# A change to a kernel

A Trainium2 kernel in Tile. Each change is traced through the code before it is run; then its result is given, and at the end why.

## The reference

~~~python
import numpy as np
import jax
import jax.numpy as jnp
def _softmax(x, axis=-1):
    return jax.nn.softmax(x, axis=axis)
def _gelu(x):
    return jax.nn.gelu(x, approximate=True)
def _silu(x):
    return jax.nn.silu(x)
def _sigmoid(x):
    return jax.nn.sigmoid(x)
def _layernorm(x, axis=-1, eps=1e-05):
    m = jnp.mean(x, axis=axis, keepdims=True)
    v = jnp.var(x, axis=axis, keepdims=True)
    return (x - m) / jnp.sqrt(v + eps)
def _scatter_add(tgt, idx, src, axis=0):
    return tgt.at[idx].add(src)
def _segment_sum(src, seg, n):
    return jax.ops.segment_sum(src, seg, n)
kernel_name = 'mk_xattn_ffn_d1_seqx_r8_828e6c'
def setup_inputs(seed: int=0):
    np.random.seed(seed)
    _w = jnp.asarray
    def _rec_inputs():
        import jax
        import jax.numpy as jnp
        _rk = jax.random.key(seed)
        x = 7.22e-05 + 1 * jax.random.normal(jax.random.fold_in(_rk, 1), (64, 128, 128), jnp.float32)
        _lenS = 128 - jax.random.randint(jax.random.fold_in(_rk, 7), (64,), 0, max(1, 128 // 4) + 1, jnp.int32)
        _lenS2 = 77 - jax.random.randint(jax.random.fold_in(_rk, 8), (64,), 0, max(1, 77 // 4) + 1, jnp.int32)
        _ctx_768P = jax.random.normal(jax.random.fold_in(_rk, 11), (64, 16, 96), jnp.float32)
        _ctx_768c = jax.random.dirichlet(jax.random.fold_in(_rk, 511), 0.3 * jnp.ones((16,), jnp.float32), (64, 77))
        _ctx_768t = jnp.einsum('bsk,bkd->bsd', _ctx_768c, _ctx_768P)
        _ctx_768t = _ctx_768t * jax.lax.rsqrt(jnp.mean(jnp.square(_ctx_768t)) + 1e-12) * 0.953939
        ctx_768 = 2.09791e-05 + 1.00001 * (_ctx_768t + 0.3 * jax.random.normal(jax.random.fold_in(_rk, 611), (64, 77, 96), jnp.float32))
        return (x, ctx_768)
    x, ctx_768 = _rec_inputs()
    def _L0_xattn_setup():
        import jax, jax.numpy as jnp
        import numpy as np
        NUM_HEADS = 16
        key = jax.random.key(seed)
        ks = jax.random.split(key, 8)
        dim, cond_dim = (128, 96)
        B, N, condN = (4, 256, 128)
        s = lambda k, shp, fan: jax.random.normal(k, shp, dtype=jnp.float32) * fan ** (-0.5)
        return {'x': jax.random.normal(ks[0], (B, N, dim), dtype=jnp.float32), 'cond': jax.random.normal(ks[1], (B, condN, cond_dim), dtype=jnp.float32), 'q_w': s(ks[2], (dim, dim), dim), 'q_b': jnp.zeros((dim,), jnp.float32), 'kv_w': s(ks[3], (cond_dim, 2 * dim), cond_dim), 'kv_b': jnp.zeros((2 * dim,), jnp.float32), 'proj_w': s(ks[4], (dim, dim), dim), 'proj_b': jnp.zeros((dim,), jnp.float32)}
    _L0_xattn_all = _L0_xattn_setup()
    _L0_xattn_in = {k: v for k, v in _L0_xattn_all.items() if k in ('q_w', 'q_b', 'kv_w', 'kv_b', 'proj_w', 'proj_b')}
    del _L0_xattn_all
    def _L0_ffn_setup():
        import jax, jax.numpy as jnp
        import numpy as np
        E = 8
        K = 2
        D = 128
        H = 4 * D
        EPS = 1e-05
        TEMP = 1.5
        key = jax.random.key(seed)
        ks = jax.random.split(key, 6)
        B, T = (2, 256)
        x = jax.random.normal(ks[0], (B, T, D), dtype=jnp.float32)
        gamma = jnp.ones((D,), dtype=jnp.float32)
        beta = jnp.zeros((D,), dtype=jnp.float32)
        router_w = jax.random.normal(ks[1], (E, D), dtype=jnp.float32) * 0.02
        W1 = jax.random.normal(ks[2], (E, D, H), dtype=jnp.float32) * 0.02
        W2 = jax.random.normal(ks[3], (E, H, D), dtype=jnp.float32) * 0.02
        return {'x': x, 'gamma': gamma, 'beta': beta, 'router_w': router_w, 'W1': W1, 'W2': W2}
    _L0_ffn_all = _L0_ffn_setup()
    _L0_ffn_in = {k: v for k, v in _L0_ffn_all.items() if k in ('gamma', 'beta', 'router_w', 'W1', 'W2')}
    del _L0_ffn_all
    return {'x': x, 'ctx_768': ctx_768, 'L0_xattn_q_w': _L0_xattn_in['q_w'], 'L0_xattn_q_b': _L0_xattn_in['q_b'], 'L0_xattn_kv_w': _L0_xattn_in['kv_w'], 'L0_xattn_kv_b': _L0_xattn_in['kv_b'], 'L0_xattn_proj_w': _L0_xattn_in['proj_w'], 'L0_xattn_proj_b': _L0_xattn_in['proj_b'], 'L0_ffn_gamma': _L0_ffn_in['gamma'], 'L0_ffn_beta': _L0_ffn_in['beta'], 'L0_ffn_router_w': _L0_ffn_in['router_w'], 'L0_ffn_W1': _L0_ffn_in['W1'], 'L0_ffn_W2': _L0_ffn_in['W2']}
def reference(x, ctx_768, L0_xattn_q_w, L0_xattn_q_b, L0_xattn_kv_w, L0_xattn_kv_b, L0_xattn_proj_w, L0_xattn_proj_b, L0_ffn_gamma, L0_ffn_beta, L0_ffn_router_w, L0_ffn_W1, L0_ffn_W2):
    import jax
    import jax.numpy as jnp
    def _L0_xattn_ref(x, cond, q_w, q_b, kv_w, kv_b, proj_w, proj_b):
        import jax, jax.numpy as jnp
        import numpy as np
        NUM_HEADS = 16
        B, N, C = x.shape
        condN = cond.shape[1]
        H = NUM_HEADS
        hd = C // H
        scale = hd ** (-0.5)
        q = (x @ q_w + q_b).reshape(B, N, H, hd).transpose(0, 2, 1, 3)
        kv = (cond @ kv_w + kv_b).reshape(B, condN, 2, H, hd)
        k = kv[:, :, 0].transpose(0, 2, 1, 3)
        v = kv[:, :, 1].transpose(0, 2, 1, 3)
        attn = jnp.einsum('bhnd,bhmd->bhnm', q * scale, k)
        attn = jax.nn.softmax(attn, axis=-1)
        out = jnp.einsum('bhnm,bhmd->bhnd', attn, v)
        out = out.transpose(0, 2, 1, 3).reshape(B, N, C)
        return out @ proj_w + proj_b
    def _L0_ffn_ref(x, gamma, beta, router_w, W1, W2):
        import jax, jax.numpy as jnp
        import numpy as np
        E = 8
        K = 2
        D = 128
        H = 4 * D
        EPS = 1e-05
        TEMP = 1.5
        res = x
        mu = jnp.mean(x, axis=-1, keepdims=True)
        var = jnp.mean(jnp.square(x - mu), axis=-1, keepdims=True)
        xn = (x - mu) * jax.lax.rsqrt(var + EPS) * gamma + beta
        logits = jnp.einsum('btd,ed->bte', xn, router_w)
        probs = jax.nn.softmax(logits / TEMP, axis=-1)
        w, idx = jax.lax.top_k(probs, K)
        wdense = jnp.sum(jax.nn.one_hot(idx, E, dtype=w.dtype) * w[..., None], axis=-2)
        h = jax.nn.silu(jnp.einsum('btd,edf->betf', xn, W1))
        y = jnp.einsum('betf,efd->betd', h, W2)
        out = jnp.einsum('bte,betd->btd', wdense, y)
        return out + res
    x = x + _L0_xattn_ref(_layernorm(x, axis=-1), ctx_768, L0_xattn_q_w, L0_xattn_q_b, L0_xattn_kv_w, L0_xattn_kv_b, L0_xattn_proj_w, L0_xattn_proj_b)
    x = x + _L0_ffn_ref(_layernorm(x, axis=-1), L0_ffn_gamma, L0_ffn_beta, L0_ffn_router_w, L0_ffn_W1, L0_ffn_W2)
    return x
_drawn_inputs = setup_inputs
def setup_inputs(seed=0):
    import zlib
    import numpy as np
    out = dict(_drawn_inputs(seed))
    spreads = {'L0_xattn_q_b': (0.0, 0.347),
     'L0_xattn_kv_b': (0.0, 0.1),
     'L0_xattn_proj_b': (0.0, 0.1),
     'L0_ffn_gamma': (1.0, 0.6),
     'L0_ffn_beta': (0.0, 0.8)}
    factors = {'L0_ffn_router_w': 8.0, 'L0_ffn_W1': 8.0, 'L0_ffn_W2': 8.0}
    for name, (base, spread) in spreads.items():
        noise = np.random.default_rng([zlib.crc32(name.encode()), seed]).standard_normal(out[name].shape)
        drawn = base * np.exp(spread * noise) if base else spread * noise
        out[name] = jnp.asarray(drawn.astype(out[name].dtype))
    for name, factor in factors.items():
        out[name] = (out[name] * factor).astype(out[name].dtype)
    return out
~~~

## The kernel

This version passes the check below. Parts that the changes do not touch are left out, as marked.

~~~python
from contextlib import ExitStack
import concourse.bass as bass
import concourse.tile as tile
from concourse import bass_utils, mybir
from concourse._compat import with_exitstack
from concourse.masks import make_identity, make_upper_triangular
F32 = mybir.dt.float32
F16 = mybir.dt.float16
I32 = mybir.dt.int32
AF = mybir.ActivationFunctionType
ALU = mybir.AluOpType
AX = mybir.AxisListType
PSUM = bass.MemoryType.PSUM
P = 128
NB = 64
NK = 77
NH = 16
HD = 8
CD = 96
NE = 8
HF = 512
G = 4
# ... lines 23 to 33 stand in the diff
def merge(*streams):
    order = [(t, n, f) for n, s in enumerate(streams) for t, f in s]
    order.sort(key=lambda o: (o[0], o[1]))
    for _, _, f in order:
        f()
def over(lo, hi, steps):
    n = len(steps)
    return [(lo + (hi - lo) * (i + 0.5) / n, f) for i, f in enumerate(steps)]
@with_exitstack
def kernel_body(ctx, tc, x, cond, q_w, q_b, kv_w, kv_b, proj_w, proj_b, gamma, beta, router_w, W1, W2, out):
    nc = tc.nc
    scale = float(HD) ** -0.5
    cp = ctx.enter_context(tc.tile_pool(name="const", bufs=1))
    p1 = ctx.enter_context(tc.tile_pool(name="p1", bufs=1))
    p2 = ctx.enter_context(tc.tile_pool(name="p2", bufs=2))
    p3 = ctx.enter_context(tc.tile_pool(name="p3", bufs=3))
    pools = {}
    for tag, n in [(t, n) for t, n in PS.items() if n]:
        pools[tag] = ctx.enter_context(tc.tile_pool(name=f"ps_{tag}", bufs=n, space=PSUM))
    def psum(use, shape, dt, name):
        tag = USE[use]
        return pools[tag].tile(shape, dt, tag=tag, name=name)
    xbt = x.rearrange("b p d -> p b d")
    cbt = cond.rearrange("b p d -> p b d")
    obt = out.rearrange("b p d -> p b d")
    ident = cp.tile([P, P], F32, name="ident")
    make_identity(nc, ident)
    ident16 = cp.tile([P, P], F16, name="ident16")
    nc.vector.tensor_copy(ident16, ident)
    tri = cp.tile([P, P], F16, name="tri")
    make_upper_triangular(nc, tri, val=1.0, diag=False)
    ones16 = cp.tile([P, P], F16, name="ones16")
    nc.vector.memset(ones16, 1.0)
    one1 = cp.tile([1, 1], F32, name="one1")
    nc.vector.memset(one1, 1.0)
    nhalf = cp.tile([P, 1], F32, name="nhalf")
    nc.vector.memset(nhalf, -0.5)
    onesb = cp.tile([P, 4, 32], F32, name="onesb")
# ... lines 72 to 81 stand in the diff
        nc.scalar.dma_start(out=t, in_=src)
        return t
    def brow(src, n, name):
        t = cp.tile([P, n], F32, name=name)
        nc.scalar.dma_start(out=t, in_=src.unsqueeze(0).broadcast_to([P, n]))
        return t
    wq = load([P, P], q_w, "wq")
    wkv = cp.tile([P, 2 * P], F32, name="wkv")
    nc.vector.memset(wkv[CD:P], 0.0)
    nc.scalar.dma_start(out=wkv[0:CD], in_=kv_w)
    nc.scalar.dma_start(out=wkv[CD : CD + 1], in_=kv_b.unsqueeze(0))
    wp = load([P, P], proj_w, "wp")
    qbr = load([1, P], q_b.unsqueeze(0), "qbr")
    rw = load([NE, P], router_w, "rw")
# ... lines 96 to 98 left out
    bps = psum("x", [P, 512], F32, "bps")
    nc.tensor.matmul(bps[:, 0:1], lhsT=qbr, rhs=one1, start=True, stop=True)
    qb = cp.tile([P, 1], F32, name="qb")
    nc.vector.tensor_copy(qb, bps[:, 0:1])
    mskc = cp.tile([P, 1], F32, name="mskc")
    nc.gpsimd.memset(mskc, 0.0)
    for h in range(NH):
        nc.gpsimd.affine_select(
            out=mskc, in_=mskc, compare_op=ALU.not_equal, fill=-1.0, base=-HD * h, pattern=[[0, 1]], channel_multiplier=1
        )
    kbds, qss = [], []
    for n in range(3):
        kbd = cp.tile([P, 4, 4, G * NK], F16, name=f"kbd{n}")
        nc.gpsimd.memset(kbd, 0.0)
        kbds.append(kbd)
        qss.append(cp.tile([P, 4, G * P], F16, name=f"qs{n}"))
    qt = cp.tile([P, 4, G * P], F16, name="qt")
    nc.vector.memset(qt[:, 3, :], 0.0)
    kt = cp.tile([P, 4, G * NK], F16, name="kt")
    nc.vector.tensor_copy(kt[:, 3, :], mskc.broadcast_to([P, G * NK]))
    qds = [nc.dram_tensor(f"q_rows_{n}", (P, 4, G * P), F16).ap() for n in range(2)]
    kds = [nc.dram_tensor(f"k_rows_{n}", (P, 4, G * NK), F16).ap() for n in range(2)]
    rps = psum("x", [P, 512], F32, "rps")
    nc.tensor.transpose(rps[:, 0:NE], rw, ident[0:NE, 0:NE])
    rwt = cp.tile([P, NE], F32, name="rwt")
    nc.vector.tensor_scalar(rwt, rps[:, 0:NE], WS, None, ALU.mult)
# ... lines 125 to 146 stand in the diff
        nc.gpsimd.memset(v, 0.0)
        vpads.append(v)
    pts, cts = [], []
    for i in range(NPT):
        t = cp.tile([P, 4, 4, P], F32, name=f"pt{i}")
        nc.gpsimd.memset(t[64:P], 0.0)
        pts.append(t)
    for i in range(3):
        t = cp.tile([P, G * NK], F32, name=f"ct{i}")
        nc.vector.memset(t[CD:P], 0.0)
        nc.vector.memset(t[CD : CD + 1], 1.0)
        cts.append(t)
    fr = {}
    def front(k):
        d = fr[k] = {}
        b0 = k * G
        def s_load():
            d["x"] = p2.tile([P, G, P], F32, tag="x", name=f"x_{k}")
            nc.sync.dma_start(out=d["x"], in_=xbt[:, b0 : b0 + G, :])
            d["c"] = p2.tile([NK, G, CD], F32, tag="c", name=f"c_{k}")
            nc.sync.dma_start(out=d["c"], in_=cbt[:, b0 : b0 + G, :])
        def s_ctx():
            ps = psum("x", [P, 512], F32, f"cps_{k}")
            for b in range(G):
                nc.tensor.transpose(ps[0:CD, b * NK : (b + 1) * NK], d["c"][:, b, :], ident[0:NK, 0:NK])
            d["ct"] = cts[k % 3]
            nc.scalar.copy(d["ct"][0:CD], ps[0:CD, 0 : G * NK])
# ... lines 174 to 190 left out
        def s_xt():
            ps = psum("x", [P, 512], F32, f"xps_{k}")
            for b in range(G):
                nc.tensor.transpose(ps[:, b * P : (b + 1) * P], d["xn"][:, b, :], ident)
            d["xt"] = p2.tile([P, G * P], F32, tag="xt", name=f"xt_{k}")
# ... lines 196 to 202 left out
        def s_q():
            t, dr = qt, qds[k % 2]
            ps = psum("x", [P, 512], F32, f"qps_{k}")
            nc.tensor.matmul(ps, lhsT=wq, rhs=d["xt"], start=True, stop=True)
# ... lines 207 to 211 left out
        def s_k():
            t, dr = kt, kds[k % 2]
            ps = psum("x", [P, 512], F32, f"kps_{k}")
# ... lines 215 to 224 left out
        def s_v():
            ps = psum("x", [P, 512], F32, f"vps_{k}")
# ... lines 227 to 234 left out
        def s_max(b, g):
            ps = psum("s", [P, 512], F32, f"sps_{k}_{b}_{g}")
            nc.tensor.matmul(
                ps[:, 0 : 4 * NK],
# ... lines 239 to 243 left out
            nc.vector.tensor_reduce(
                d["m"][:, :, g, b], ps[:, 0 : 4 * NK].rearrange("p (i c) -> p i c", c=NK), AX.X, ALU.max
            )
        def s_mt():
            ps = psum("x", [64, P], F16, f"mps_{k}")
            nc.tensor.transpose(ps, d["m"].rearrange("p i g b -> p (i g b)"), ident16)
            mt = p2.tile([64, P], F16, tag="mt", name=f"mt_{k}")
            nc.scalar.copy(mt, ps)
            for i in range(4):
                r = 32 * i + 3
                nc.sync.dma_start(
                    out=d["qs"][r : r + 1].rearrange("o g (b n) -> o (g b) n", n=P), in_=mt[16 * i : 16 * i + 16, :]
                )
        return dict(
            load=[s_load],
            ln=[s_ln],
            qkv=[s_xt, s_ctx, s_k, s_q],
            v=[s_v],
# ... lines 262 to 275 stand in the diff
            d = fr[k]
# ... lines 277 to 284 stand in the diff
            for g in range(4):
                nc.tensor.matmul(
                    ps[:, g, :],
                    lhsT=d["ks"][:, g, i, b * NK : (b + 1) * NK],
                    rhs=d["qs"][:, g, b * P : (b + 1) * P],
                    start=True,
                    stop=True,
                )
            nc.scalar.activation(e["pt", b][0:NK, i], ps, AF.Exp, scale=scale)
        def s_av(b):
            d = fr[k]
            ps = psum("av", [P, 2, P], F32, f"av_{k}_{b}")
            pt = e["pt", b]
            for w in range(2):
                for i in range(4):
                    for j in range(4):
                        nc.tensor.matmul(
                            ps[32 * j : 32 * j + 32, w, :],
# ... lines 303 to 309 left out
            rd = p2.tile([P, P], F32, tag="rd", name=f"rd_{k}_{b}")
            nc.vector.reciprocal(rd, ps[:, 0, :])
            e["ot", b] = p2.tile([P, P], F32, tag="ot", name=f"ot_{k}_{b}")
            nc.vector.tensor_tensor(e["ot", b], ps[:, 1, :], rd, ALU.mult)
        def s_pp(b):
            d = fr[k]
            pp = psum("pp", [P, 512], F32, f"pp_{k}_{b}")
            nc.tensor.matmul(pp[:, 0:P], lhsT=e["ot", b], rhs=wp, start=True, stop=True)
            nc.vector.tensor_tensor(e["x1"][:, b, :], pp[:, 0:P], d["xb"][:, b, :], ALU.add)
            nc.vector.bn_stats(e["st"][:, b, :], e["x1"][:, b, :])
        def s_ln():
            mv = p2.tile([P, G, 2], F32, tag="mv1", name=f"mv1_{k}")
            for b in range(G):
                nc.vector.bn_aggr(mv[:, b, :], e["st"][:, b, :])
            r = p2.tile([P, 6, G], F32, tag="r1", name=f"r1_{k}")
            nb_ = nhalf.broadcast_to([P, G])
            V = nc.vector
            mu, va = mv[:, :, 0], mv[:, :, 1]
            V.tensor_scalar(r[:, 2, :], va, EPS, None, ALU.add)
            with tc.high_priority(HP):
                nc.gpsimd.tensor_tensor(r[:, 0, :], r[:, 2, :], nb_, ALU.pow)
            V.tensor_tensor(r[:, 3, :], r[:, 0, :], va, ALU.mult)
            V.tensor_tensor(r[:, 3, :], r[:, 3, :], r[:, 0, :], ALU.mult)
            V.tensor_scalar(r[:, 3, :], r[:, 3, :], EPS, None, ALU.add)
            with tc.high_priority(HP):
                nc.gpsimd.tensor_tensor(r[:, 1, :], r[:, 3, :], nb_, ALU.pow)
            V.tensor_scalar(r[:, 2, :], r[:, 0, :], 1.0, None, ALU.add)
            V.scalar_tensor_tensor(r[:, 3, :], mu, -1.0, r[:, 0, :], ALU.mult, ALU.mult)
            V.tensor_tensor(r[:, 4, :], r[:, 0, :], r[:, 1, :], ALU.mult)
# ... lines 339 to 345 stand in the diff
            for b in range(G):
                x1 = e["x1"][:, b, :]
                nc.scalar.activation(
                    base[:, b, :], x1, AF.Identity, bias=r[:, 3, b : b + 1], scale=r[:, 2, b : b + 1]
                )
            with tc.high_priority(HP):
                nc.gpsimd.tensor_tensor(xf, xf, gab.unsqueeze(1).broadcast_to([P, G, P]), ALU.mult)
            with tc.high_priority(HP):
                nc.gpsimd.tensor_tensor(xf, xf, beb.unsqueeze(1).broadcast_to([P, G, P]), ALU.add)
# ... lines 355 to 361 stand in the diff
                    nc.tensor.transpose(ps[:, b, a, :], xs[:, b, a, :], ident16)
            xt = p2.tile([P, G, 2, P], F16, tag="xft", name=f"xft_{k}")
            nc.scalar.copy(xt, ps)
            pl = psum("f", [P, 512], F32, f"lgp_{k}")
            for b in range(G):
                o = pl[:, b * NE : (b + 1) * NE]
# ... lines 368 to 580 stand in the diff
    def put(lo, hi, fs):
        steps.append(over(lo, hi, fs))
    for k in range(NG):
        f, b_ = fronts[k], backs[k]
        s_ = float(k)
        put(s_ + AT["load"], s_ + AT["load"] + 0.1, f["load"])
        put(s_ + AT["ln"], s_ + AT["ln"] + 0.1, f["ln"])
        put(s_ + AT["qkv"], s_ + AT["qkv"] + 0.3, f["qkv"])
        put(s_ + AT["v"], s_ + AT["v"] + 0.1, f["v"])
        put(s_ + AT["mx"], s_ + AT["mx2"], f["mx"])
        put(s_ + AT["mt"], s_ + AT["mt"] + 0.05, f["mt"])
        put(s_ + AT["ln1"], s_ + AT["ln1"] + 0.1, b_["ln"])
        put(s_ + AT["lg"], s_ + AT["lg"], b_["lg"])
    for n in range(NB + 2):
        at = []
        for q in range(4):
            if n < NB:
                at.append(lambda n=n, q=q: backs[n // G]["st"](n % G, q))
            if q == 1 and 0 < n <= NB:
                at.append(lambda n=n: backs[(n - 1) // G]["av"]((n - 1) % G))
# ... lines 601 to 621 stand in the diff
    "ctx_768",
    "L0_xattn_q_w",
    "L0_xattn_q_b",
    "L0_xattn_kv_w",
    "L0_xattn_kv_b",
    "L0_xattn_proj_w",
    "L0_xattn_proj_b",
    "L0_ffn_gamma",
# ... lines 630 to 634 left out
_OUTS = [((NB, P, P), "float32")]
def kernel(**inputs):
# ... lines 637 to 643 left out
    for name in _INS:
        a = _np.ascontiguousarray(inputs[name])
        arrays[f"in_{name}_dram"] = a
        args.append(nc.dram_tensor(f"in_{name}_dram", a.shape, _mybir.dt.from_np(a.dtype), kind="ExternalInput").ap())
    for i, (shape, dtype) in enumerate(_OUTS):
        dt = _mybir.dt.from_np(_np.dtype(dtype))
        args.append(nc.dram_tensor(f"out_{i}_dram", shape, dt, kind="ExternalOutput").ap())
# ... lines 651 to 654 left out
~~~

## The check

Each version is built for the chip and then run in the instruction-level simulator with its race detector on. The run must end, and the outputs must be finite and agree with the reference within bounds. A version can fail by a data race, a semaphore race, a deadlock, NaN or inf, wrong values, a read of memory that it has not written, or a refusal by the build. The simulator fills memory that was never written with NaN and refuses most reads of bytes that still belong to an earlier tile. Tile gives a tile its slot at its first write; tiles of one tag take their slots in the order in which the code first writes them, while other ready work may be reordered; a deadlock over slots is found when the kernel is built.

## Change 1, to the kernel above

~~~diff
--- before.py
+++ after.py
@@ -23,11 +23,13 @@
 NG = NB // G
 EPS = 1e-5
 WS = 64.0
-CHUNKS = [3, 4, 4, 3, 2]
-NBASE = 10
-NXS = 7
+CHUNKS = [8, 7, 1]
+NBASE = 12
+NXS = 3
+NW = 4
+NX = 3
 NPT = 2
-AT = dict(load=-3.0, ln=-2.4, qkv=-1.7, v=-0.75, mx=-0.95, mx2=-0.25, mt=-0.2, ln1=1.35, lg=1.65, route=1.7, sc=1.6, fd=0.1, cd=1.0, tail=2.0)
+AT = dict(load=-3.0, ln=-2.4, qkv=-1.7, v=-0.75, mx=-0.95, mx2=-0.25, mt=-0.2, ln1=1.35, lg=1.65, route=1.7, sc=0.4, fd=0.1, pace=0.09, wl=3.0, xl=2.0, cg=0.02, cd=0.25)
 HP = 1
 PS = dict(av=1, s=3, mm=2, st=2)
 USE = dict(av="av", pp="mm", s="s", x="mm", f="mm", st="st", h="s", d="s", y="s")
@@ -72,10 +74,33 @@
     nc.vector.memset(onesb, 0.0)
     for i in range(4):
         nc.vector.memset(onesb[0:NK, i, 8 * i : 8 * i + 8], 1.0)
-    tmax = max(2 * G * c + 7 for c in CHUNKS)
+    ck, starts, chunk_of = {}, [], []
+    for c, n in enumerate(CHUNKS):
+        starts.append(sum(CHUNKS[:c]))
+        chunk_of += [c] * n
+        upto = [8 * i + 1 for i in range(n - 1)] + [8 * n + 7]
+        ck[c] = dict(n=n, cap=n * G * P + P, steps=[v - u for u, v in zip([0] + upto, upto)], xs={}, base={})
+    tmax = max(max(C["steps"]) for C in ck.values())
     io_e = cp.tile([P, NE], F32, name="io_e")
     nc.gpsimd.iota(io_e, pattern=[[-1, NE]], base=NE, channel_multiplier=0, allow_small_or_imprecise_dtypes=True)
-    io_t = cp.tile([1, tmax, NE], F32, name="io_t")
+    cbase, cdone = [], []
+    for c in range(len(CHUNKS)):
+        t = cp.tile([P, NE], F32, name=f"cbase{c}")
+        nc.gpsimd.iota(t, pattern=[[ck[c]["cap"], NE]], base=0, channel_multiplier=0, allow_small_or_imprecise_dtypes=True)
+        cbase.append(t)
+        t = cp.tile([P, NE + 1], F32, name=f"cdone{c}")
+        nc.gpsimd.iota(
+            t, pattern=[[ck[c]["cap"] // P, NE + 1]], base=0, channel_multiplier=0, allow_small_or_imprecise_dtypes=True
+        )
+        cdone.append(t)
+    io_tok = cp.tile([P, G], F32, name="io_tok")
+    nc.gpsimd.iota(io_tok, pattern=[[2 * P, G]], base=0, channel_multiplier=2, allow_small_or_imprecise_dtypes=True)
+    tri9 = cp.tile([P, NE + 1, NE + 1], F32, name="tri9")
+    nc.gpsimd.memset(tri9, 1.0)
+    nc.gpsimd.affine_select(
+        out=tri9, in_=tri9, compare_op=ALU.is_ge, fill=0.0, base=0, pattern=[[P, NE + 1], [-1, NE + 1]], channel_multiplier=0
+    )
+    io_t = cp.tile([P, tmax, NE], F32, name="io_t")
     nc.gpsimd.iota(io_t, pattern=[[1, tmax], [0, NE]], base=0, channel_multiplier=0, allow_small_or_imprecise_dtypes=True)
     def load(shape, src, name):
         t = cp.tile(shape, F32, name=name)
@@ -125,22 +150,31 @@
     rwh = cp.tile([P, 2, NE], F16, name="rwh")
     nc.vector.tensor_copy(rwh[:, 0, :], rwt)
     nc.vector.tensor_tensor(rwh[:, 1, :], rwt, rwh[:, 0, :], ALU.subtract)
-    w1t = nc.dram_tensor("w1_split", (NE * P, 2 * HF), F16).ap()
-    disp = [nc.dram_tensor(f"disp_{i}", (tmax * P, 2 * P), F16).ap() for i in range(2)]
-    ybuf = [nc.dram_tensor(f"yexp_{i}", (tmax * P, P), F32).ap() for i in range(2)]
-    zt = cp.tile([P, 2 * P], F16, name="zt")
+    wt = nc.dram_tensor("w_rows", (NE * P, 2 * HF), F32).ap()
+    disp = [nc.dram_tensor(f"disp_{c}", (NE * C["cap"] + 7 * P, P + 2), F32).ap() for c, C in ck.items()]
+    ytok = [nc.dram_tensor(f"ytok_{c}", (2 * C["n"] * G * P, P), F32).ap() for c, C in ck.items()]
+    zt = cp.tile([P, P + 2], F32, name="zt")
     nc.vector.memset(zt, 0.0)
+    nc.vector.memset(zt[:, P : P + 1], float(4 * NB * P))
     def prep_expert(e):
-        w32 = p3.tile([P, HF], F32, tag="w2", name=f"w32_{e}")
+        w32 = p2.tile([P, HF], F32, tag="w32", name=f"w32_{e}")
         nc.sync.dma_start(out=w32, in_=W1[e])
-        wh = p3.tile([P, 2, HF], F16, tag="w1", name=f"wh_{e}")
-        nc.scalar.activation(wh[:, 0, :], w32, AF.Copy, scale=WS)
-        nc.vector.scalar_tensor_tensor(wh[:, 1, :], w32, WS, wh[:, 0, :], ALU.mult, ALU.subtract)
-        nc.sync.dma_start(out=w1t[e * P : (e + 1) * P, :], in_=wh.rearrange("p a f -> p (a f)"))
-    def zero_disp(i):
+        wh = p2.tile([P, 2 * HF], F32, tag="w1", name=f"wh_{e}", bufs=NW)
+        w16 = wh[:, 0:HF].bitcast(F16)
         nc.sync.dma_start(
-            out=disp[i].rearrange("(t p) d -> p t d", p=P), in_=zt.unsqueeze(1).broadcast_to([P, tmax, 2 * P])
+            out=wh[:, HF : 2 * HF].rearrange("p (c d) -> p c d", d=P),
+            in_=W2[e].rearrange("(c f) d -> f c d", f=P),
         )
+        nc.scalar.activation(w16[:, 0:HF], w32, AF.Copy, scale=WS)
+        nc.vector.scalar_tensor_tensor(w16[:, HF : 2 * HF], w32, WS, w16[:, 0:HF], ALU.mult, ALU.subtract)
+        nc.sync.dma_start(out=wt[e * P : (e + 1) * P, :], in_=wh)
+    def zero_tail(c):
+        n = NE * ck[c]["cap"]
+        i = nc.sync.dma_start(
+            out=disp[c][n : n + 7 * P, :].rearrange("(t p) d -> p t d", p=P), in_=zt.unsqueeze(1).broadcast_to([P, 7, P + 2])
+        ).ins
+        tc.add_to_no_dep_group(f"sc{c}", i)
+        ck[c]["wr", 0] = [i]
     vpads = []
     for i in range(2):
         v = cp.tile([P, G, 4, 4, 32], F32, name=f"vpad{i}")
@@ -262,14 +296,6 @@
             mx=[lambda b=b, g=g: s_max(b, g) for b in range(G) for g in range(4)],
             mt=[s_mt],
         )
-    ck = {c: dict(nb=G * n, nt=2 * G * n + 7) for c, n in enumerate(CHUNKS)}
-    def chunk_tiles(c):
-        nb = ck[c]["nb"]
-        ck[c].update(
-            lg=p2.tile([P, nb, NE], F32, tag="lg", name=f"lg_{c}"),
-            xs={},
-            base={},
-        )
     def back(k, c, kc):
         e = {}
         def s_st(b, i):
@@ -277,8 +303,6 @@
             if i == 0:
                 e["pt", b] = pts[(k * G + b) % NPT]
                 if b == 0:
-                    if kc == 0:
-                        chunk_tiles(c)
                     e["x1"] = p2.tile([P, G, P], F32, tag="x1", name=f"x1_{k}")
                     e["st"] = p2.tile([P, G, 6], F32, tag="st1", name=f"st1_{k}")
             ps = psum("st", [NK, 4, P], F32, f"stp_{k}_{b}_{i}")
@@ -339,7 +363,8 @@
             V.tensor_tensor(r[:, 5, :], r[:, 3, :], r[:, 1, :], ALU.mult)
             xf = p2.tile([P, G, P], F32, tag="xf", name=f"xf_{k}")
             base = ck[c]["base"][kc] = p2.tile([P, G, P], F32, tag="base", name=f"base_{k}", bufs=NBASE)
-            xs = ck[c]["xs"][kc] = p2.tile([P, G, 2, P], F16, tag="xs", name=f"xs_{k}", bufs=NXS)
+            ck[c]["xs"][kc] = p2.tile([P, G, P + 2], F32, tag="xs", name=f"xs_{k}", bufs=NXS)
+            xs = ck[c]["xs"][kc][:, :, 0:P].bitcast(F16).rearrange("p b (a d) -> p b a d", a=2)
             for b in range(G):
                 x1 = e["x1"][:, b, :]
                 nc.scalar.activation(xf[:, b, :], x1, AF.Identity, bias=r[:, 5, b : b + 1], scale=r[:, 4, b : b + 1])
@@ -355,7 +380,7 @@
             nc.vector.tensor_copy(xs[:, :, 0, :], xf)
             nc.vector.tensor_tensor(xs[:, :, 1, :], xf, xs[:, :, 0, :], ALU.subtract)
         def s_lg():
-            xs = ck[c]["xs"][kc]
+            xs = ck[c]["xs"][kc][:, :, 0:P].bitcast(F16).rearrange("p b (a d) -> p b a d", a=2)
             ps = psum("f", [P, G, 2, P], F16, f"xfp_{k}")
             for b in range(G):
                 for a in range(2):
@@ -368,213 +393,240 @@
                 nc.tensor.matmul(o, lhsT=xt[:, b, 0, :], rhs=rwh[:, 0, :], start=True, stop=False)
                 nc.tensor.matmul(o, lhsT=xt[:, b, 0, :], rhs=rwh[:, 1, :], start=False, stop=False)
                 nc.tensor.matmul(o, lhsT=xt[:, b, 1, :], rhs=rwh[:, 0, :], start=False, stop=True)
-            nc.vector.tensor_copy(
-                ck[c]["lg"][:, kc * G : (kc + 1) * G, :].rearrange("p b e -> p (b e)"), pl[:, 0 : G * NE]
-            )
+            lg = ck[c]["lg", kc] = p2.tile([P, G, NE], F32, tag="lg", name=f"lg_{k}")
+            nc.vector.tensor_copy(lg.rearrange("p b e -> p (b e)"), pl[:, 0 : G * NE])
         return dict(st=s_st, av=s_av, pp=s_pp, ln=[s_ln], lg=[s_lg])
-    def route(c):
+    def route(k, c, kc):
         C = ck[c]
-        nb, nt = C["nb"], C["nt"]
         V = nc.vector
-        def t3(name, tag, dt=F32):
-            return p1.tile([P, nb, NE], dt, tag=tag, name=f"{name}_{c}")
-        def t2(name, dt=F32):
-            return p1.tile([P, nb], dt, tag=name, name=f"{name}_{c}")
+        def t4(name):
+            return p1.tile([P, 2, G, NE], F32, tag=name, name=f"{name}_{k}")
+        def t2(name, shape=(P, G), dt=F32):
+            return p1.tile(list(shape), dt, tag=name, name=f"{name}_{k}")
         def bc(a):
-            return a.unsqueeze(2).broadcast_to([P, nb, NE])
-        pref = io_e.unsqueeze(1).broadcast_to([P, nb, NE])
-        lg = C["lg"]
-        hot, pr = [], []
-        oh = p1.tile([P, 2, nb, NE], F32, tag="oh", name=f"oh_{c}")
-        mx = p1.tile([P, 2, nb], F32, tag="mx", name=f"mx_{c}")
-        cur = lg
+            return a.unsqueeze(2).broadcast_to([P, G, NE])
+        if kc == 0:
+            C["run"] = cbase[c][:, :]
+            C["done"] = cdone[c][:, :]
+        pref = io_e.unsqueeze(1).broadcast_to([P, G, NE])
+        lg = C["lg", kc]
+        oh, tmp, cur = t4("oh"), t4("tmp"), lg
+        mx, f2 = t2("mx", (P, 2, G)), t2("f2", (P, 2, G))
         for j in range(2):
             V.tensor_reduce(mx[:, j, :], cur, AX.X, ALU.max)
-            q = t3(f"q{j}", "ta")
+            q = tmp[:, j]
             V.tensor_tensor(q, cur, bc(mx[:, j, :]), ALU.is_ge)
             V.tensor_tensor(q, q, pref, ALU.mult)
-            f = t2(f"f{j}")
-            V.tensor_reduce(f, q, AX.X, ALU.max)
-            V.tensor_tensor(oh[:, j], q, bc(f), ALU.is_ge)
+            V.tensor_reduce(f2[:, j, :], q, AX.X, ALU.max)
+            V.tensor_tensor(oh[:, j], q, bc(f2[:, j, :]), ALU.is_ge)
             if j == 0:
-                cur = t3("cur", "tb")
+                cur = t2("cur", (P, G, NE))
                 V.scalar_tensor_tensor(cur, oh[:, 0], -1e30, lg, ALU.mult, ALU.add)
-        ex = t3("ex", "tc")
+        tail = C["xs"][kc][:, :, P : P + 2]
+        V.tensor_copy(tail[:, :, 1], f2[:, 0, :])
+        V.tensor_scalar(tail[:, :, 0], io_tok, float(2 * kc * G * P), None, ALU.add)
+        both = t2("both", (P, G, NE), F16)
+        V.tensor_tensor(both, oh[:, 0], oh[:, 1], ALU.add)
+        pr = psum("f", [P, 512], F32, f"rank_{k}")
+        n = G * NE
+        for b in range(G):
+            for a in range(b + 1):
+                nc.tensor.matmul(
+                    pr[:, b * NE : (b + 1) * NE], lhsT=ones16 if a < b else tri, rhs=both[:, a, :], start=a == 0, stop=a == b
+                )
+        for b in range(G):
+            nc.tensor.matmul(
+                pr[:, n : n + NE], lhsT=ones16, rhs=both[:, b, :], start=b == 0, stop=b == G - 1
+            )
+        pos = t2("pos", (P, G, NE))
+        V.tensor_tensor(
+            pos,
+            pr[:, 0:n].rearrange("p (b e) -> p b e", e=NE),
+            C["run"][:, 0:NE].unsqueeze(1).broadcast_to([P, G, NE]),
+            ALU.add,
+        )
+        run = p2.tile([P, NE], F32, tag="run", name=f"run_{k}")
+        V.tensor_tensor(run, C["run"][:, 0:NE], pr[:, n : n + NE], ALU.add)
+        C["run"] = run
+        V.tensor_tensor(tmp, oh, pos.unsqueeze(1).broadcast_to([P, 2, G, NE]), ALU.mult)
+        V.tensor_reduce(f2, tmp, AX.X, ALU.add)
+        idx = C["idx", kc] = p2.tile([P, 2, G], I32, tag="idx", name=f"idx_{k}")
+        V.tensor_copy(idx, f2)
+        ex = t2("ex", (P, G, NE))
         V.tensor_tensor(ex, lg, bc(mx[:, 0, :]), ALU.subtract)
         nc.scalar.activation(ex, ex, AF.Exp, scale=1.0 / (1.5 * WS))
+        last = kc == C["n"] - 1
+        N = C["steps"][kc]
+        ci = p1.tile([P, NE], I32, tag="ci", name=f"ci_{k}")
+        if last:
+            C["zrow"] = p2.tile([1, NE], I32, tag="zrow", name=f"zrow_{k}")
+            V.tensor_copy(C["zrow"], run[0:1, :])
+            V.tensor_scalar(ci, run, 127.0, None, ALU.add)
+        else:
+            V.tensor_copy(ci, run)
+        V.tensor_scalar(ci, ci, 7, None, ALU.arith_shift_right)
+        full = p1.tile([P, NE + 1], F32, tag="full", name=f"full_{k}")
+        V.tensor_copy(full[:, 0:NE], ci)
+        V.tensor_copy(full[:, NE : NE + 1], cdone[c][:, NE : NE + 1])
+        av = p1.tile([P, NE + 1], F32, tag="avl", name=f"avl_{k}")
+        V.tensor_tensor(av, full, C["done"], ALU.subtract)
+        sq = p1.tile([P, NE + 1, NE + 1], F32, tag="sq", name=f"sq_{k}")
+        V.tensor_tensor(sq, tri9, av.unsqueeze(1).broadcast_to([P, NE + 1, NE + 1]), ALU.mult)
+        cum = p1.tile([P, NE + 1], F32, tag="cum", name=f"cum_{k}")
+        V.tensor_reduce(cum, sq, AX.X, ALU.add)
+        cmp_ = p1.tile([P, tmax, NE], F32, tag="cmp", name=f"cmp_{k}")
+        cm = cmp_[:, 0:N, :]
+        V.tensor_tensor(cm, io_t[:, 0:N, :], cum[:, 0:NE].unsqueeze(1).broadcast_to([P, N, NE]), ALU.is_ge)
+        ef = p1.tile([P, tmax], F32, tag="ef", name=f"ef_{k}")
+        V.tensor_reduce(ef[:, 0:N], cm, AX.X, ALU.add)
+        sel = C["sel", kc] = p2.tile([P, 2, tmax], I32, tag="sel", name=f"sel_{k}", bufs=3)
+        es = C["es", kc] = p2.tile([P, tmax], F32, tag="es", name=f"es_{k}", bufs=3)
+        V.tensor_scalar(es[:, 0:N], ef[:, 0:N], -1.0, float(NE), ALU.mult, ALU.add)
+        V.tensor_scalar(sel[:, 0, 0:N], ef[:, 0:N], float(NE - 1), float(P), ALU.min, ALU.mult)
+        val = p1.tile([P, NE + 1], F32, tag="val", name=f"val_{k}")
+        V.tensor_tensor(val, full, cum, ALU.subtract)
+        dl = p1.tile([P, NE], F32, tag="dl", name=f"dl_{k}")
+        V.tensor_tensor(dl, val[:, 1 : NE + 1], val[:, 0:NE], ALU.subtract)
+        V.tensor_tensor(cm, cm, dl.unsqueeze(1).broadcast_to([P, N, NE]), ALU.mult)
+        V.tensor_reduce(ef[:, 0:N], cm, AX.X, ALU.add)
+        V.tensor_tensor(ef[:, 0:N], ef[:, 0:N], io_t[:, 0:N, 0], ALU.add)
+        V.tensor_scalar(sel[:, 1, 0:N], ef[:, 0:N], val[:, 0:1], float(P), ALU.add, ALU.mult)
+        if not last:
+            mc = p1.tile([P, NE + 1], F32, tag="mc", name=f"mc_{k}")
+            V.tensor_scalar(mc, cum, float(N), None, ALU.min)
+            done = p2.tile([P, NE + 1], F32, tag="done", name=f"done_{k}")
+            V.tensor_tensor(done, C["done"], mc, ALU.add)
+            V.tensor_tensor(done[:, 1:NE], done[:, 1:NE], mc[:, 0 : NE - 1], ALU.subtract)
+            V.tensor_copy(done[:, NE : NE + 1], cdone[c][:, NE : NE + 1])
+            C["done"] = done
         sm = t2("sm")
         V.tensor_reduce(sm, ex, AX.X, ALU.add)
         V.reciprocal(sm, sm)
-        C["w"] = p2.tile([P, 2, nb], F32, tag="w", name=f"w_{c}", bufs=3)
-        t = t3("t", "ta")
-        for j in range(2):
-            V.tensor_tensor(t, ex, oh[:, j], ALU.mult)
-            s = t2(f"s{j}")
-            V.tensor_reduce(s, t, AX.X, ALU.add)
-            V.scalar_tensor_tensor(C["w"][:, j, :], s, 1.0 / (2.0 * WS), sm, ALU.mult, ALU.mult)
-        both = t3("both", "both", F16)
-        V.tensor_tensor(both, oh[:, 0], oh[:, 1], ALU.add)
-        pr_ = psum("f", [P, 512], F32, f"rank_{c}")
-        bf = both.rearrange("p b e -> p (b e)")
-        n = nb * NE
-        nc.tensor.matmul(pr_[:, 0:n], lhsT=tri, rhs=bf, start=True, stop=True)
-        nc.tensor.matmul(pr_[:, 256 : 256 + n], lhsT=ones16, rhs=bf, start=True, stop=True)
-        ca, cb = t3("ca", "tb"), t3("cb", "td")
-        V.memset(ca[:, 0:1, :], 0.0)
-        tot = pr_[:, 256 : 256 + n].rearrange("p (b e) -> p b e", e=NE)
-        V.tensor_copy(ca[:, 1:nb, :], tot[:, 0 : nb - 1, :])
-        sft = 1
-        while sft < nb:
-            V.tensor_copy(cb[:, 0:sft, :], ca[:, 0:sft, :])
-            V.tensor_tensor(cb[:, sft:nb, :], ca[:, sft:nb, :], ca[:, 0 : nb - sft, :], ALU.add)
-            ca, cb = cb, ca
-            sft *= 2
-        cnt = p1.tile([P, NE], F32, tag="cnt", name=f"cnt_{c}")
-        V.tensor_tensor(cnt, tot[:, nb - 1, :], ca[:, nb - 1, :], ALU.add)
-        ci = p1.tile([P, NE], I32, tag="ci", name=f"ci_{c}")
-        V.tensor_scalar(ci, cnt, 127.0, None, ALU.add)
-        V.tensor_scalar(ci, ci, 7, None, ALU.arith_shift_right)
-        a, b = (p1.tile([P, NE], F32, tag=f"te{i}", name=f"te{i}_{c}") for i in range(2))
-        tl = p1.tile([P, NE], F32, tag="tl", name=f"tl_{c}")
-        V.tensor_copy(tl, ci)
-        V.tensor_copy(a, ci)
-        for s_ in (1, 2, 4):
-            V.tensor_copy(b[:, 0:s_], a[:, 0:s_])
-            V.tensor_tensor(b[:, s_:NE], a[:, s_:NE], a[:, 0 : NE - s_], ALU.add)
-            a, b = b, a
-        ss = p1.tile([P, NE], F32, tag="ss", name=f"ss_{c}")
-        V.tensor_tensor(ss, a, tl, ALU.subtract)
-        V.tensor_scalar(ss, ss, 128.0, None, ALU.mult)
-        pos = t3("pos", "te")
-        V.tensor_tensor(pos, pr_[:, 0:n].rearrange("p (b e) -> p b e", e=NE), ca, ALU.add)
-        V.tensor_tensor(pos, pos, ss.unsqueeze(1).broadcast_to([P, nb, NE]), ALU.add)
-        C["idx"] = p2.tile([P, 2, nb], I32, tag="idx", name=f"idx_{c}", bufs=3)
-        for j in range(2):
-            V.tensor_tensor(t, pos, oh[:, j], ALU.mult)
-            f = t2(f"pf{j}")
-            V.tensor_reduce(f, t, AX.X, ALU.add)
-            V.tensor_copy(C["idx"][:, j, :], f)
-        te = p1.tile([1, nt, NE], F32, tag="tcmp", name=f"tcmp_{c}")
-        V.tensor_tensor(te, io_t[:, 0:nt, :], a[0:1, :].unsqueeze(1).broadcast_to([1, nt, NE]), ALU.is_ge)
-        ef = p1.tile([1, nt], F32, tag="ef", name=f"ef_{c}")
-        V.tensor_reduce(ef, te, AX.X, ALU.add)
-        V.tensor_scalar(ef, ef, float(NE - 1), None, ALU.min)
-        C["eid"] = p2.tile([1, nt], I32, tag="eid", name=f"eid_{c}")
-        V.tensor_copy(C["eid"], ef)
-    def scatter(c):
-        S = []
+        V.tensor_tensor(tmp, oh, ex.unsqueeze(1).broadcast_to([P, 2, G, NE]), ALU.mult)
+        V.tensor_reduce(f2, tmp, AX.X, ALU.add)
+        w = C["w", kc] = p2.tile([P, 2, G], F32, tag="w", name=f"w_{k}", bufs=NG)
+        V.scalar_tensor_tensor(w, f2, 1.0 / (2.0 * WS), sm.unsqueeze(1).broadcast_to([P, 2, G]), ALU.mult, ALU.mult)
+    def scatter(k, c, kc):
         C = ck[c]
+        W = f"sc{c}"
         def one(b, j):
             i = nc.gpsimd.indirect_dma_start(
-                out=disp[c % 2][0 : C["nt"] * P, :],
-                out_offset=bass.IndirectOffsetOnAxis(ap=C["idx"][:, j, b : b + 1], axis=0),
-                in_=C["xs"][b // G][:, b % G].rearrange("p a d -> p (a d)"),
+                out=disp[c][0 : NE * C["cap"], :],
+                out_offset=bass.IndirectOffsetOnAxis(ap=C["idx", kc][:, j, b : b + 1], axis=0),
+                in_=C["xs"][kc][:, b, :],
                 in_offset=None,
             ).ins
-            if b or j:
-                tc.declare_no_dep(i, group=f"sc{c}", reason="every slot is written by one token")
-            tc.add_to_no_dep_group(f"sc{c}", i)
-        for b in range(C["nb"]):
-            for j in range(2):
-                S.append(lambda b=b, j=j: one(b, j))
-        return S
-    def ffn(c):
-        S = []
+            tc.declare_no_dep(i, group=W, reason="every slot is written by one token")
+            tc.declare_no_dep(i, group=f"ld{c}", reason="loads before this read full tiles of earlier tokens")
+            tc.add_to_no_dep_group(W, i)
+            tc.add_to_no_dep_group(f"{W}_{kc}", i)
+            C.setdefault(("wr", kc), []).append(i)
+        return [lambda b=b, j=j: one(b, j) for b in range(G) for j in range(2)]
+    def pad(c):
         C = ck[c]
-        nt = C["nt"]
-        e = {}
-        def s_w(t):
-            ev = nc.sync.value_load(C["eid"][0:1, t : t + 1], min_val=0, max_val=NE - 1)
-            e["w1", t] = p3.tile([P, 2, 4, P], F16, tag="w1", name=f"w1_{c}_{t}")
-            nc.sync.dma_start(out=e["w1", t].rearrange("p a c f -> p (a c f)"), in_=w1t[bass.ds(ev * P, P), :])
-            e["w2", t] = p3.tile([P, 4, P], F32, tag="w2", name=f"w2_{c}_{t}")
-            nc.sync.dma_start(
-                out=e["w2", t], in_=W2.rearrange("e f d -> (e f) d")[bass.ds(ev * HF, HF), :].rearrange("(c f) d -> f c d", f=P)
+        W = f"sc{c}"
+        kc = C["n"] - 1
+        def one(e):
+            r = nc.sync.value_load(C["zrow"][0:1, e : e + 1], min_val=0, max_val=NE * C["cap"] - P)
+            i = nc.sync.dma_start(out=disp[c][bass.ds(r, P), :], in_=zt).ins
+            tc.declare_no_dep(i, group=W, reason="rows past the last token of an expert")
+            tc.declare_no_dep(i, group=f"ld{c}", reason="loads before this read full tiles")
+            tc.add_to_no_dep_group(W, i)
+            tc.add_to_no_dep_group(f"{W}_{kc}", i)
+            C.setdefault(("wr", kc), []).append(i)
+        return [lambda e=e: one(e) for e in range(NE)]
+    sync_dep = mybir.DependencyInfo(mybir.DependencyClass.Sync, mybir.DependencyReason.DATA)
+    ft = []
+    for c in range(len(CHUNKS)):
+        u = 0
+        for kc, n in enumerate(ck[c]["steps"]):
+            for t in range(n):
+                ft.append(dict(c=c, kc=kc, t=t, n=len(ft), end=(kc == ck[c]["n"] - 1 and t == n - 1)))
+    def ffn(F):
+        c, kc, t, n = F["c"], F["kc"], F["t"], F["n"]
+        C = ck[c]
+        hi = (NE * C["cap"] // P + 7) * P
+        e = F
+        def s_w():
+            ev = nc.sync.value_load(C["sel", kc][0:1, 0, t : t + 1], min_val=0, max_val=(NE - 1) * P)
+            e["w"] = p2.tile([P, 2 * HF], F32, tag="w1", name=f"w1_{n}", bufs=NW)
+            nc.sync.dma_start(out=e["w"], in_=wt[bass.ds(ev, P), :])
+        def s_x():
+            rv = nc.sync.value_load(C["sel", kc][0:1, 1, t : t + 1], min_val=0, max_val=hi - P)
+            e["xd"] = p2.tile([P, P + 2], F32, tag="xd", name=f"xd_{n}", bufs=NX)
+            i = nc.sync.dma_start(out=e["xd"], in_=disp[c][bass.ds(rv, P), :]).ins
+            for q in range(kc + 1, C["n"]):
+                tc.declare_no_dep(i, group=f"sc{c}_{q}", reason="a full tile of earlier tokens")
+            for q in range(kc + 1):
+                for w in C.get(("wr", q), []):
+                    tc.add_manual_dep(i, w.name, sync_dep, reason="rows of the tile")
+            tc.add_to_no_dep_group(f"ld{c}", i)
+        def s_t():
+            ps = psum("d", [P, 2, P], F16, f"dps_{n}")
+            x16 = e["xd"][:, 0:P].bitcast(F16)
+            for a in range(2):
+                nc.tensor.transpose(ps[:, a, :], x16[:, a * P : (a + 1) * P], ident16)
+            e["yi"] = p2.tile([P, 1], I32, tag="yi", name=f"yi_{n}", bufs=4)
+            nc.vector.scalar_tensor_tensor(
+                e["yi"], e["xd"][:, P + 1 : P + 2], C["es", kc][:, t : t + 1], e["xd"][:, P : P + 1], ALU.not_equal, ALU.add
             )
-        def s_x(u):
-            n = min(4, nt - u)
-            e["xd", u] = p2.tile([P, 4, 2 * P], F16, tag="xd", name=f"xd_{c}_{u}")
-            nc.sync.dma_start(
-                out=e["xd", u][:, 0:n, :], in_=disp[c % 2][u * P : (u + n) * P, :].rearrange("(t p) d -> p t d", p=P)
-            )
-        def s_t(t):
-            if t == 0:
-                for u in range(min(3, nt)):
-                    s_w(u)
-                s_x(0)
-            if t + 3 < nt:
-                s_w(t + 3)
-            if t % 4 == 0 and t + 4 < nt:
-                s_x(t + 4)
-            xd = e["xd", t - t % 4]
-            ps = psum("d", [P, 2, P], F16, f"dps_{c}_{t}")
-            for a in range(2):
-                nc.tensor.transpose(ps[:, a, :], xd[:, t % 4, a * P : (a + 1) * P], ident16)
-            e["xt", t] = p2.tile([P, 2, P], F16, tag="dxt", name=f"dxt_{c}_{t}")
-            nc.scalar.copy(e["xt", t], ps)
-        def s_h(t):
-            w1 = e["w1", t]
-            xt = e["xt", t]
-            h = psum("h", [P, 4, P], F32, f"h_{c}_{t}")
+            e["xt"] = p2.tile([P, 2, P], F16, tag="dxt", name=f"dxt_{n}")
+            nc.scalar.copy(e["xt"], ps)
+        def s_h():
+            w1 = e["w"][:, 0:HF].bitcast(F16).rearrange("p (a c f) -> p a c f", a=2, f=P)
+            xt = e["xt"]
+            h = psum("h", [P, 4, P], F32, f"h_{n}")
             for f in range(4):
                 nc.tensor.matmul(h[:, f, :], lhsT=w1[:, 0, f, :], rhs=xt[:, 0, :], start=True, stop=False)
                 nc.tensor.matmul(h[:, f, :], lhsT=w1[:, 0, f, :], rhs=xt[:, 1, :], start=False, stop=False)
                 nc.tensor.matmul(h[:, f, :], lhsT=w1[:, 1, f, :], rhs=xt[:, 0, :], start=False, stop=True)
-            th = p2.tile([P, 4, P], F32, tag="th", name=f"th_{c}_{t}")
+            th = p2.tile([P, 4, P], F32, tag="th", name=f"th_{n}")
             nc.scalar.activation(th, h, AF.Tanh, scale=0.5 / WS)
-            e["hs", t] = p2.tile([P, 4, P], F32, tag="hs", name=f"hs_{c}_{t}")
-            nc.vector.scalar_tensor_tensor(e["hs", t], th, 1.0, h, ALU.add, ALU.mult)
-        def s_y(t):
-            hs = e["hs", t]
-            w2 = e["w2", t]
-            if t % 4 == 0:
-                e["ys"] = p2.tile([P, 4, P], F32, tag="ys", name=f"ys_{c}_{t}")
-            ps = psum("y", [P, P], F32, f"yps_{c}_{t}")
+            e["hs"] = p2.tile([P, 4, P], F32, tag="hs", name=f"hs_{n}")
+            nc.vector.scalar_tensor_tensor(e["hs"], th, 1.0, h, ALU.add, ALU.mult)
+        def s_y():
+            w2 = e["w"][:, HF : 2 * HF].rearrange("p (c d) -> p c d", d=P)
+            ps = psum("y", [P, P], F32, f"yps_{n}")
             for f in range(4):
-                nc.tensor.matmul(ps, lhsT=hs[:, f, :], rhs=w2[:, f, :], start=(f == 0), stop=(f == 3))
-            ys = e["ys"]
-            nc.scalar.copy(ys[:, t % 4, :], ps)
-            if t % 4 == 3 or t == nt - 1:
-                n = t % 4 + 1
-                t0 = t - t % 4
-                nc.sync.dma_start(
-                    out=ybuf[c % 2][t0 * P : (t0 + n) * P, :].rearrange("(t p) d -> p t d", p=P), in_=ys[:, 0:n, :]
-                )
-        def nop():
-            pass
-        for t in range(nt + 2):
-            S.append((lambda t=t: s_t(t)) if t < nt else nop)
-            S.append((lambda t=t: s_h(t - 1)) if 0 < t <= nt else nop)
-            S.append((lambda t=t: s_y(t - 2)) if t > 1 else nop)
-        return S
+                nc.tensor.matmul(ps, lhsT=e["hs"][:, f, :], rhs=w2[:, f, :], start=(f == 0), stop=(f == 3))
+            ys = p2.tile([P, P], F32, tag="ys", name=f"ys_{n}", bufs=NX)
+            nc.scalar.copy(ys, ps)
+            rows = 2 * C["n"] * G * P
+            i = nc.gpsimd.indirect_dma_start(
+                out=ytok[c],
+                out_offset=bass.IndirectOffsetOnAxis(ap=e["yi"], axis=0),
+                in_=ys,
+                in_offset=None,
+                bounds_check=rows - 1,
+                oob_is_err=False,
+            ).ins
+            tc.declare_no_dep(i, group=f"y{c}", reason="every row goes to a slot of its own")
+            tc.add_to_no_dep_group(f"y{c}", i)
+        return dict(w=s_w, x=s_x, t=s_t, h=s_h, y=s_y)
     def combine(c):
         S = []
         C = ck[c]
         e = {}
-        def one(b):
-            if b % G == 0:
-                e["o"] = p2.tile([P, G, P], F32, tag="o", name=f"o_{c}_{b}")
-            g = p2.tile([P, 2, P], F32, tag="g", name=f"g_{c}_{b}", bufs=4)
-            for j in range(2):
-                nc.gpsimd.indirect_dma_start(
-                    out=g[:, j, :],
-                    out_offset=None,
-                    in_=ybuf[c % 2][0 : C["nt"] * P, :],
-                    in_offset=bass.IndirectOffsetOnAxis(ap=C["idx"][:, j, b : b + 1], axis=0),
-                )
-            t = p2.tile([P, P], F32, tag="cmb", name=f"cmb_{c}_{b}")
-            w = C["w"]
-            nc.vector.scalar_tensor_tensor(t, g[:, 0, :], w[:, 0, b : b + 1], C["base"][b // G][:, b % G, :], ALU.mult, ALU.add)
-            nc.vector.scalar_tensor_tensor(e["o"][:, b % G, :], g[:, 1, :], w[:, 1, b : b + 1], t, ALU.mult, ALU.add)
-            if b % G == G - 1:
-                bb = starts[c] * G + b - G + 1
-                nc.sync.dma_start(out=obt[:, bb : bb + G, :], in_=e["o"])
-        for b in range(C["nb"]):
-            S.append(lambda b=b: one(b))
+        def s_g(kc):
+            e["g", kc] = p2.tile([P, G, 2, P], F32, tag="g", name=f"g_{c}_{kc}")
+            nc.sync.dma_start(
+                out=e["g", kc].rearrange("p b j d -> p b (j d)"),
+                in_=ytok[c][2 * kc * G * P : 2 * (kc + 1) * G * P, :].rearrange("(b p j) d -> p b (j d)", p=P, j=2),
+            )
+        def s_o(kc, b):
+            if b == 0:
+                e["o"] = p2.tile([P, G, P], F32, tag="o", name=f"o_{c}_{kc}")
+            g, w = e["g", kc][:, b], C["w", kc]
+            t = p2.tile([P, P], F32, tag="cmb", name=f"cmb_{c}_{kc}_{b}")
+            nc.vector.scalar_tensor_tensor(t, g[:, 0, :], w[:, 0, b : b + 1], C["base"][kc][:, b, :], ALU.mult, ALU.add)
+            nc.vector.scalar_tensor_tensor(e["o"][:, b, :], g[:, 1, :], w[:, 1, b : b + 1], t, ALU.mult, ALU.add)
+            if b == G - 1:
+                b0 = (starts[c] + kc) * G
+                nc.sync.dma_start(out=obt[:, b0 : b0 + G, :], in_=e["o"])
+        for kc in range(C["n"]):
+            S.append(lambda kc=kc: s_g(kc))
+            S += [lambda kc=kc, b=b: s_o(kc, b) for b in range(G)]
         return S
-    starts = [sum(CHUNKS[:c]) for c in range(len(CHUNKS))]
-    ends = [starts[c] + CHUNKS[c] - 1 for c in range(len(CHUNKS))]
-    chunk_of = [c for c, n in enumerate(CHUNKS) for _ in range(n)]
     fronts = [front(k) for k in range(NG)]
     backs = [back(k, chunk_of[k], k - starts[chunk_of[k]]) for k in range(NG)]
     steps = []
@@ -601,21 +653,35 @@
             if q == 0 and n > 1:
                 at.append(lambda n=n: backs[(n - 2) // G]["pp"]((n - 2) % G))
         put(n / G, (n + 1) / G, at)
-    put(0.0, 0.3, [lambda i=i: zero_disp(i) for i in range(2)])
-    put(0.3, 2.3, [lambda e=e: prep_expert(e) for e in range(NE)])
-    route_at = [ends[c] + AT["route"] for c in range(len(CHUNKS))]
-    sc_len = [AT["sc"] * CHUNKS[c] / 4.0 for c in range(len(CHUNKS))]
-    f_at = []
-    for c in range(len(CHUNKS)):
-        f_at.append(max([route_at[c] + sc_len[c] + AT["fd"]] + [t + 0.3 for t in f_at[-1:]]))
-    f_at.append(f_at[-1] + AT["tail"])
-    for c in range(len(CHUNKS)):
-        r = route_at[c]
-        put(r, r, [lambda c=c: route(c)])
-        put(r + 0.02, r + 0.02 + sc_len[c], scatter(c))
-        put(f_at[c], f_at[c + 1], ffn(c))
-        e_ = f_at[c + 1] + 0.02
-        put(e_, e_ + AT["cd"] * CHUNKS[c] / 4.0, combine(c))
+    put(0.0, 0.3, [lambda i=i: zero_tail(i) for i in range(len(CHUNKS))])
+    put(0.3, 2.0, [lambda e=e: prep_expert(e) for e in range(NE)])
+    avail = {}
+    for k in range(NG):
+        c = chunk_of[k]
+        kc = k - starts[c]
+        r = k + AT["route"]
+        put(r, r, [lambda k=k, c=c, kc=kc: route(k, c, kc)])
+        put(r + 0.02, r + 0.02 + AT["sc"], scatter(k, c, kc))
+        if kc == ck[c]["n"] - 1:
+            put(r + 0.03, r + 0.05, pad(c))
+        avail[c, kc] = r
+    p = -1e9
+    for F in ft:
+        S = ffn(F)
+        a = avail[F["c"], F["kc"]]
+        p = max(a + AT["sc"] + AT["fd"], p + AT["pace"])
+        d = AT["pace"]
+        pw = max(a + 0.01, p - AT["wl"] * d)
+        px = max(a + 0.03 + AT["sc"], p - AT["xl"] * d)
+        put(pw, pw, [S["w"]])
+        put(px, px, [S["x"]])
+        put(p, p, [S["t"]])
+        put(p + d * 1.01, p + d * 1.01, [S["h"]])
+        put(p + d * 2.02, p + d * 2.02, [S["y"]])
+        if F["end"]:
+            q = p + 2.1 * d + AT["cg"]
+            n = CHUNKS[F["c"]]
+            put(q, q + AT["cd"] * n, combine(F["c"]))
     merge(*steps)
 _INS = [
     "x",
~~~

### Trace

1. Hunks in order.
   - Constants: CHUNKS [8,7,1], NBASE 12, NXS 3, NW 4, NX 3, new pacing in AT.
   - Constant tiles: `ck`, `cbase`, `cdone`, `io_tok`, `tri9`, and `io_t` on 128 partitions.
   - DRAM: `w_rows`, one `disp` and one `ytok` per chunk; `prep_expert` repacked; `zero_disp` replaced by `zero_tail`.
   - `chunk_tiles` removed; `xs` widened to P+2 fp32 with an fp16 view; `lg` per group.
   - `route` per group, with carried `run` and `done`; new `pad`; `scatter` with no-dependency groups.
   - `ffn` per tile, tags w1, xd, dxt, yi, th, hs, ys; results scattered to `ytok`; `combine` reads `ytok`.
   - Schedule: `avail`, `pw`, `px`, `p`.

2. Tile counts. For n=8, `upto` is 1,9,17,25,33,41,49,71, so steps are 1,8,8,8,8,8,8,22 and tmax is 22. For n=7 the steps end at 63, for n=1 there are 15. After group kc, 1024(kc+1) rows sit in 8 experts, at most 127 of each in a partial tile, so at least 8kc+1 tiles are full. At the end at most 8n+7 tiles exist. The counts are sound, and the 7 tail tiles cover the surplus steps.

3. Capacity. `cap=n*G*P+P` is 4224 for chunk 0, 33 tiles per expert. One expert takes at most one assignment per token, 4096 rows, and `pad` adds 128 rows from `zrow`. It fits. The `disp` tensor holds 8*4224+896 rows. `zero_tail` writes only the last 896 and `pad` one 128-row block per expert; the rest is written only where tokens are scattered.

4. Row positions. `pos` adds the strict-upper ranks, the earlier b totals through `ones16`, and `C["run"]`, which starts at e*cap. Each accumulation group runs start to stop before the next one opens in that bank, so no partial sum loses its bits. `both` reaches 0 or 1 in fp16, exact. This places tokens correctly.

5. Tile selection needs `cum[i]` to be the inclusive prefix sum of `av`. The code is `V.tensor_tensor(sq, tri9, av.unsqueeze(1)...)` then `V.tensor_reduce(cum, sq, AX.X, ALU.add)`, so cum[i] = sum over j of tri9[i,j]*av[j]. Does `tri9` hold 1 exactly where j <= i?

6. `tri9` is set to 1.0, then filtered with `compare_op=ALU.is_ge, fill=0.0, base=0, pattern=[[P, NE + 1], [-1, NE + 1]], channel_multiplier=0`. The kept condition is 128*i - j >= 0. The same form in `mskc` (base -8h, multiplier 1) shows the base plus the multiplier times the partition; its pattern step is 0. Row i=0 keeps j=0. Row i=1 gives 128-j with j at most 8, hence all ones; rows 2 to 8 likewise. A prefix mask would need a step of 1 on i; here P is 128. So cum[0]=av[0], and cum[1] to cum[8] all equal the total.

7. Does a later line cancel this? `ef` counts the e with t >= cum[e]. For t below av[0] it is 0; for av[0] <= t < total it is 1, whatever expert owns the tile; at t >= total it is 8. Experts 2 to 7 are therefore never selected. The row tile is `val[1]+t` = full[1]-total+t. `done` repeats the error: for e>=2, mc[e]-mc[e-1]=0, so their tiles stay pending and the total stays large. Nothing repairs it.

8. Numbers at chunk 0, kc=1, N=8. Suppose an even load of 2 full tiles each: total is near 15, full[1]=35, av[0] is 1 or 2. At t=2 the row tile is 35-15+2=22, that is rows 2816 to 2943. These lie in expert 0's region, tiles 0 to 32, where only tiles 0 and 1 are written so far, with room up to a count that a balanced chunk does not approach. The other t up to 7 read tiles 23 to 27. Bounds of `value_load` hold, so nothing refuses the row here. Dependencies on the scatters do not supply bytes that no scatter writes.

9. Consequence. The load of `e["xd"]` reads DRAM that the kernel never wrote, which the simulator holds as NaN. The transpose of the fp16 view, the W1 matmuls and `yi` all depend on that load. The true tiles of experts 2 to 7 never reach `ytok`, so `combine`'s `s_g` also loads rows never written.

10. A second consequence in chunk 2: cap is 640, five tiles. With total near 12 and full[1] near 7, t=1 gives about -4, below `min_val=0`. That comes after chunk 0.

11. Remaining places. The w1 tag: `w` of n+4 is issued at p+d while `s_y` of n stands at p+2.02d. Its load on the sync queue would wait for `s_y(n)`, whose `xd` was issued at p-2d and whose weights came earlier, so no cycle shows there. `xd` with 3 slots: n+3 at p+d follows `s_t(n)` at p. The base tag: base_12 at 13.35 follows combine 0's first group near 11.7.

12. Races on `disp`. Loads of group kc exclude only later groups' scatters and name earlier writers through `tc.add_manual_dep`. The reason given, full tiles, is true only with correct selection; with step 8's rows the unwritten region is read anyway. A misplaced read beside a later scatter is possible, though not certain. The sum of SBUF space cannot be formed with lines left out.

13. Weighing. The mask step of P instead of 1 fails on every schedule: the filled tiles of experts 2 to 7 are never run, and unwritten DRAM rows are loaded from `disp` and from `ytok`. The forecast is NaN turning up, with the unwritten-read class as its close neighbour and finite wrong values next.

Verdict before the run: it produces NaN or inf (chance of passing: 4 in 100).

### Result

The version produced NaN or inf.

~~~text
NonfiniteError: disp_0 has 16640 nan elements, 100%
~~~

## Trying a fix

Step 6 found the fault. The 16640 in the message is 128 * 130, one whole `[P, P + 2]` load of `disp_0`, every element NaN. The repair must let `tri9` keep exactly j <= i, so its first pattern step must be 1.

~~~diff
--- before.py
+++ after.py
@@ -99,5 +99,5 @@
     nc.gpsimd.memset(tri9, 1.0)
     nc.gpsimd.affine_select(
-        out=tri9, in_=tri9, compare_op=ALU.is_ge, fill=0.0, base=0, pattern=[[P, NE + 1], [-1, NE + 1]], channel_multiplier=0
+        out=tri9, in_=tri9, compare_op=ALU.is_ge, fill=0.0, base=0, pattern=[[1, NE + 1], [-1, NE + 1]], channel_multiplier=0
     )
     io_t = cp.tile([P, tmax, NE], F32, name="io_t")
~~~

The condition becomes i - j >= 0, so `cum` is the inclusive prefix sum, `val[e] + t` points at a pending tile of expert e, and surplus steps land in the zeroed tail. No tile, count or space total changes. The remaining risk is a fault hidden until now, chiefly a race between `disp` loads and later scatters with their dependencies removed; the row arithmetic argues against it. Chance of passing: 87 in 100.

The patched version passed the check.

The run confirms that the one mask step was the only fault the check met; the pass was in the simulator, and the patched version was not run on a chip. The patch cures the fault: `cum` becomes a true inclusive prefix sum and no check or dependency is touched. It gives up no overlap and no part of the change. No other printed pattern shows the same slip.

## Why change 1 failed

The deciding rule comes from the code: a mask that feeds running sums must be a prefix mask. Before the change the tile counts were summed without a mask; the loop `for s_ in (1, 2, 4)` built the prefix sum by shifted adds. A chip would compute the same wrong row tiles and never run the filled tiles of experts 2 to 7, so it would be harmed too (not run).

The trace in hindsight. Steps 6 and 7 decided it: the step P makes rows 1 to 8 all ones, and no later line undoes that. Step 8's sample recounts correctly (35-15+2=22, rows 2816 to 2943), though its even load is assumed.

Steps 7 and 11 each hold a false statement. Step 7 says that the tiles of experts 2 to 7 "stay pending and the total stays large". They stay pending, but `done[1]` takes the whole credit mc[1]-mc[0], so the credits still sum to min(total, N), av[1] drops by the excess, and the total is what the right mask would give. Its "never selected" holds for filled tiles only: at t >= total `ALU.min` with `float(NE - 1)` picks expert 7's weights for the tail rows. Step 11 says "combine 0's first group near 11.7". Chunk 0's last tile has p=9.2+21*0.09=11.09, so q is about 11.30; 40 steps over 2.0 put that group's last `s_o` at about 11.52. The order before 13.35 stands.

The failing result settles that an unwritten `disp_0` tile was read, but not at which group or step. Step 9's `ytok` path and step 10's negative row come later and were not reached. Both follow from the same mask, so the patched version has neither. Its pass also bears out step 11's slots and shows no race of the kind step 12 held possible.

To carry over. When a change builds a triangular mask from an index pattern, evaluate the kept condition for rows 0, 1 and 2 with the actual steps, then check that the sums taken through it are prefix sums before they choose row addresses.
